# A change to a kernel

A Trainium2 kernel in raw Bass. Each change is traced through the code before it is run; then its result is given, and at the end why.

## The inputs

From the reference program:

~~~python
kernel_name = 'mk_decoder_postln_d1_seqx_r8_d62d4e'
~~~

The reference program's inputs, by name, type and shape:

~~~text
x: float32 [64, 128, 128]
ctx_768: float32 [64, 77, 96]
L0_attn_attention_mask: float32 [4, 128]
L0_attn_rel_embeddings: float32 [64, 128]
L0_attn_Wq: float32 [128, 128]
L0_attn_bq: float32 [128]
L0_attn_Wk: float32 [128, 128]
L0_attn_bk: float32 [128]
L0_attn_Wv: float32 [128, 128]
L0_attn_bv: float32 [128]
L0_attn_Wo: float32 [128, 128]
L0_attn_bo: float32 [128]
L0_attn_ln_scale: float32 [128]
L0_attn_ln_bias: float32 [128]
L0_xattn_W_d2v: float32 [128, 96]
L0_xattn_b_d2v: float32 [128]
L0_xattn_W_img: float32 [128, 128]
L0_xattn_b_img: float32 [128]
L0_xattn_W_txt: float32 [128, 128]
L0_xattn_b_txt: float32 [128]
L0_xattn_W_att0: float32 [64, 128]
L0_xattn_b_att0: float32 [64]
L0_xattn_W_att1: float32 [64, 128]
L0_xattn_b_att1: float32 [64]
L0_xattn_W_f1: float32 [512, 256]
L0_xattn_b_f1: float32 [512]
L0_xattn_W_f2: float32 [128, 512]
L0_xattn_b_f2: float32 [128]
L0_ffn_Wg: float32 [4, 128, 4]
L0_ffn_bg: float32 [4, 4]
L0_ffn_W1: float32 [4, 128, 512]
L0_ffn_b1: float32 [4, 512]
L0_ffn_W2: float32 [4, 512, 128]
L0_ffn_b2: float32 [4, 128]
~~~

## The kernel

This version passes the check below. Parts that the changes do not touch are left out, as marked.

~~~python
import math
from contextlib import ExitStack
import numpy as np
import concourse.bass as bass
from concourse import mybir
F32 = mybir.dt.float32
F16 = mybir.dt.float16
BF16 = mybir.dt.bfloat16
ALU = mybir.AluOpType
ACT = mybir.ActivationFunctionType
AX_X = mybir.AxisListType.X
AX_XY = mybir.AxisListType.XY
RMAX = bass.bass_isa.ReduceOp.max
P = 128
B, S, H = 64, 128, 128
NB = 4
NBLK = B // NB
TOK = NB * S
NH = 16
DH = H // NH
SPAN = 32
MAX_REL = 64
ATT_SCALE = -1.0 / math.sqrt(3.0 * DH)
HG = 4
UNITS = NB * NH // HG
UPB = NH // HG
NG = NH // HG
K3 = 3 * HG * DH
WIN = 2 * S - 1
ROWX = 2 * NG * 2 * NB
RPC = TOK // ROWX
# ... lines 32 to 37 stand in the diff
ACT_CHUNKS = tuple((c, f) for c in range(CHUNKS) for f in range(2) if (c, f) not in DVE_CHUNKS)
HALVES = ((0, 0), (0, 1), (1, 0))
def by_act(c):
    return sum(1 for k, f in ACT_CHUNKS if k <= c)
def by_dve(c):
    return sum(1 for k, f in DVE_CHUNKS if k <= c)
def row_x(kind, g, j, b):
    return ((kind * NG + g) * 2 + j) * NB + b
class Count:
    def __init__(self, sem, per, credit=0):
        self.sem, self.per, self.credit = sem, per, credit
    def at(self, i, n):
        return i * self.per + (n + self.credit)
def position_buckets():
    mid = SPAN // 2
    r = np.arange(-(S - 1), S)
    def bucket(rel):
        size = np.where(np.abs(rel) < mid, mid - 1, np.abs(rel)).astype(np.float64)
        log = np.ceil(np.round(np.log(size / mid) / math.log((MAX_REL - 1) / mid) * (mid - 1), 5)) + mid
        return np.where(size <= mid, size, log * np.sign(rel)).astype(int)
    c2p = np.clip(bucket(r) + SPAN, 0, 2 * SPAN - 1)
    p2c = np.clip(-bucket(-r) + SPAN, 0, 2 * SPAN - 1)
    return c2p, p2c
def runs(column):
    out, at = [], 0
    while at < len(column):
        end = at
        while end < len(column) and column[end] == column[at]:
            end += 1
        out.append((at, end - at, int(column[at])))
        at = end
    return out
def hold(eng, spare, sem, value):
    eng.wait_ge(sem, value)
    eng.sem_inc(spare, 1)
def identity(pool, tile, n, done, first):
    pool.memset(tile, 0.0).then_inc(done, 1)
    pool.wait_ge(done, first + 1)
    pool.affine_select(out=tile, in_=tile, compare_op=ALU.not_equal, fill=1.0, base=0,
                       pattern=[[-1, n]], channel_multiplier=1).then_inc(done, 1)
def bin_of(bucket):
    if bucket >= 3 * SPAN // 2:
        return bucket - SPAN
    return bucket if bucket < SPAN // 2 else None
def attention_stage(nc, held, dr, X):
    with ExitStack() as ctx:
        def sb(name, shape, dt=F32):
            return ctx.enter_context(nc.sbuf_tensor("a_" + name, shape, dt))
        def bank(name, dt=F32):
            return ctx.enter_context(nc.psum_tensor("a_" + name, [P, 512], dt))
        def sem(name):
            return held.enter_context(nc.semaphore("a_" + name))
# ... lines 90 to 98 left out
        group_mask = sb("group_mask", [P, HG])
# ... lines 100 to 104 left out
        KD = sb("KD", [P, NG, HG, NB, S], F16)
# ... lines 106 to 108 left out
        VN = sb("VN", [P, NB, NH, DH])
        V = sb("V", [P, NB, NH, DH + 1])
        T = sb("T", [P, 3, HG, S])
        nm = sb("nm", [P, 3, HG])
        E = sb("E", [P, 3, HG, S])
        ET = sb("ET", [P, 3, HG, S])
        rs = sb("rs", [P, 2, NH])
        On = sb("On", [P, 2, H])
        OT = sb("OT", [P, 2, S])
        XO, XL, R = (sb(n, [P, NB, H]) for n in ("XO", "XL", "R"))
        st = sb("st", [P, NB, 6])
        mv = sb("mv", [P, NB, 2])
        rstd = sb("rstd", [P, NB])
        flat = POS[:, :, :, :].rearrange("p f x r -> p (f x r)")
        rel, relT, pos = flat[0:2 * SPAN, 0:H], flat[:, 128:192], flat[:, 192:256]
        WkS = flat[:, 256:640].rearrange("p (g n) -> p g n", g=NG)
        PK = flat[0:K3, 640:896].rearrange("p (g n) -> p g n", g=NG)
        D = flat[0:K3, 896:1152].rearrange("p (g k n) -> p g k n", g=NG, k=2)
        c32 = flat[0:K3, 1152:1160].rearrange("p (k g) -> p k g", k=2)
        rows3 = flat[:, 1160:1172].rearrange("p (a g) -> p a g", a=3)
        col4 = flat[:, 1172:1300].rearrange("p (a n) -> p a n", a=4)
        onecol = flat[:, 1300:1332]
        term = flat[:, 1332:1335]
        flat16 = AB[:, :, :, :, :, :].rearrange("p s k g j b -> p (s k g j b)")
        Dh = flat16[0:K3, 0:256].rearrange("p (g k n) -> p g k n", g=NG, k=2)
        DS = flat16[0:K3, 256:512].rearrange("p (g k n) -> p g k n", g=NG, k=2)
        ch = flat16[0:K3, 512:520].rearrange("p (k g) -> p k g", k=2)
        cs = flat16[0:K3, 520:528].rearrange("p (k g) -> p k g", k=2)
        PS = flat16[0:K3, 1024:2048].rearrange("p (k g n) -> p k g n", k=2, g=NG)
        bh = flat16[:, 2048:4096].rearrange("p (n c) -> p n c", n=4)
        bG = [bank("G0"), bank("G1")]
        bS = [bank("S0"), bank("S1")]
        bE = [bank("E0"), bank("E1")]
        bO = bank("O")
        bM = bank("M")
        loaded, consts = sem("loaded"), sem("consts")
        tab_ps, tab, built = sem("tab_ps"), sem("tab"), sem("built")
        xb, xT_ps, xT_ok, v_ps, vn_ok, v_ok, kd_ok = (
            Count(sem(n), 1) for n in ("xb", "xT_ps", "xT_ok", "v_ps", "vn_ok", "v_ok", "kd_ok"))
        qk_ps, hi_ok, lo_ok = (Count(sem(n), 2) for n in ("qk_ps", "hi_ok", "lo_ok"))
        qn_in, kn_in = Count(sem("qn_in"), 16 * 3 * NG), Count(sem("kn_in"), 16 * 3 * NG)
        a_ps, hm_ok = Count(sem("a_ps"), TILES), Count(sem("hm_ok"), TILES)
        ab_ok = Count(sem("ab_ok"), TILES, credit=2)
        g_ps = Count(sem("g_ps"), CHUNKS)
        ga_ok = Count(sem("ga_ok"), len(ACT_CHUNKS))
        gd_ok = Count(sem("gd_ok"), len(DVE_CHUNKS))
        s_ps = Count(sem("s_ps"), UNITS)
        t_ok = Count(sem("t_ok"), UNITS, credit=2)
        e_ok = Count(sem("e_ok"), UNITS, credit=3)
        et_ps = Count(sem("et_ps"), UNITS, credit=3)
# ... lines 159 to 165 stand in the diff
        x_ok = Count(sem("x_ok"), 2)
        r_ok = Count(sem("r_ok"), 1, credit=1)
        link_s = Count(sem("link"), 7, credit=1)
        var_ok = Count(sem("var_ok"), 2)
        rstd_ok = Count(sem("rstd_ok"), 2)
        spare_pool, spare_dve, spare_sp = sem("spare_pool"), sem("spare_dve"), sem("spare_sp")
        block = ctx.enter_context(nc.Block())
        c2p_col, p2c_col = position_buckets()
        loads = [(dr["rel"], rel), (dr["Wk"], Wk[:, :]), (dr["bk"].rearrange("(p a) -> p a", a=1), bk[:, :])]
        loads += [(dr["bk"].rearrange("(g p) -> p g", g=NG), bkS[32 * a:32 * a + 32, :]) for a in range(3)]
        loads += [(dr["bq"].rearrange("(p a) -> p a", a=1), bq[:, :]), (dr["Wq"], Wq[:, :]), (dr["Wv"], Wv[:, :]),
                  (dr["bv"].rearrange("(a n) -> a n", a=1).to_broadcast([P, H]), bv_all[:, :])]
        late = [(dr["x"].rearrange("b s h -> s b h"), X[:, 0:B, :]), (dr["Wo"], Wo[:, :]),
                (dr["bo"].rearrange("(a n) -> a n", a=1).to_broadcast([P, H]), bo_all[:, :]),
                (dr["ln_scale"].rearrange("(a n) -> a n", a=1).to_broadcast([P, H]), scale_all[:, :]),
                (dr["ln_bias"].rearrange("(a n) -> a n", a=1).to_broadcast([P, H]), bias_all[:, :])]
        EARLY, LOADS = 16 * len(loads), 16 * (len(loads) + len(late))
        @block.sync
        def _(sp):
            def stack_queries(i, nxt):
                if nxt:
                    hold(sp, spare_sp, a_ps.sem, a_ps.at(i, TILES))
                    hold(sp, spare_sp, kd_ok.sem, kd_ok.at(i, 1))
                hold(sp, spare_sp, lo_ok.sem, lo_ok.at(i, 2 * nxt + 1))
                for g in range(NG):
                    for a, src in enumerate((QH, QH, QL)):
                        sp.dma_start(QN[32 * a:32 * a + 32, g, :, :].rearrange("p s b -> p (s b)"),
                                     src[32 * g:32 * g + 32, :]).then_inc(qn_in.sem, 16)
            def stack_keys(i, nxt):
                hold(sp, spare_sp, lo_ok.sem, lo_ok.at(i, 2 * nxt + 2))
                for g in range(NG):
                    for a, src in enumerate((KH, KL, KH)):
                        sp.dma_start(KN[32 * a:32 * a + 32, g, :, :].rearrange("p s b -> p (s b)"),
                                     src[32 * g:32 * g + 32, :]).then_inc(kn_in.sem, 16)
            with nc.allow_non_contiguous_dma(reason="bias columns, once"):
                for src, dst in loads + late:
                    sp.dma_start(dst, src).then_inc(loaded, 16)
            def body(i):
                stack_queries(i, 1)
                stack_keys(i, 1)
            stack_queries(0, 0)
            stack_keys(0, 0)
            body(0)
            with sp.Fori(1, NBLK - 1) as i:
                body(i)
        @block.gpsimd
        def _(pool):
            def copy_block(i, nxt):
# ... lines 214 to 217 left out
            def residuals(i):
                hold(pool, spare_pool, link_s.sem, link_s.at(i, 0))
# ... lines 220 to 223 left out
            def spread_keys(i, nxt):
                if nxt:
                    hold(pool, spare_pool, s_ps.sem, s_ps.at(i, UNITS))
# ... lines 227 to 229 left out
                for h in range(HG):
# ... lines 231 to 233 left out
            def values_out(i, nxt):
                if nxt:
                    hold(pool, spare_pool, pv.sem, pv.at(i, UNITS))
                hold(pool, spare_pool, vn_ok.sem, vn_ok.at(i, 1 + nxt))
                pool.tensor_copy(V[:, :, :, 0:DH], VN[:, :, :, :]).then_inc(v_ok.sem, 1)
# ... lines 239 to 247 left out
            const(pool.affine_select(out=rows3, in_=rows3, compare_op=ALU.is_ge, fill=0.0, base=0,
                                     pattern=[[-32, 3], [-DH, HG]], channel_multiplier=1))
            const(pool.affine_select(out=rows3, in_=rows3, compare_op=ALU.is_ge, fill=0.0, base=DH - 1,
                                     pattern=[[32, 3], [DH, HG]], channel_multiplier=-1))
# ... lines 252 to 265 left out
            const(pool.memset(V[:, :, :, DH:DH + 1], 1.0))
# ... lines 267 to 277 left out
            def body(i, first=False, last=False):
                if not last:
                    copy_block(i, 1)
                if not first:
# ... lines 282 to 286 left out
            body(0, first=True)
            with pool.Fori(1, NBLK - 1) as i:
                body(i)
            body(NBLK - 1, last=True)
            powers(NBLK - 1)
        @block.tensor
        def _(pe):
            def transposes(i, nxt):
                pe.wait_ge(xb.sem, xb.at(i, 1 + nxt))
                if nxt:
                    pe.wait_ge(r_ok.sem, r_ok.at(i, 0))
# ... lines 298 to 303 left out
                pe.matmul(bG[1][:, :], Wk[:, :], xT[:, :, :], start=True, stop=True).then_inc(qk_ps.sem, 1)
            def project_v(i, nxt):
                for b in range(NB):
                    last = pe.matmul(bM[:, b * S:(b + 1) * S], xT[:, :, b], Wv[:, :], start=True, stop=True)
                last.then_inc(v_ps.sem, 1)
            def bucket_tile(i, nxt, n):
                kind, g, j = n // (2 * NG), n // 2 % NG, n % 2
                if n < 2:
                    pe.wait_ge(lo_ok.sem, lo_ok.at(i, 2 * nxt + n + 1))
                else:
                    pe.wait_ge(ab_ok.sem, ab_ok.at(i, TILES * nxt + n - 1))
                if n == 0:
                    pe.wait_ge(qn_in.sem, qn_in.at(i, qn_in.per * (1 + nxt)))
                if n == 2 * NG:
                    pe.wait_ge(kn_in.sem, kn_in.at(i, kn_in.per * (1 + nxt)))
                pe.matmul(bG[n % 2][:, :], table[:, g, kind, j, :], (QN, KN)[kind][:, g, :, :],
                          start=True, stop=True).then_inc(a_ps.sem, 1)
            def position_chunk(i, nxt, c):
                banks = (bG, bS)[c % 2]
                if c == 0:
                    pe.wait_ge(ab_ok.sem, ab_ok.at(i, TILES * (1 + nxt)))
                if c == 1 and nxt:
                    pe.wait_ge(t_ok.sem, t_ok.at(i, UNITS))
                if c >= 2:
                    pe.wait_ge(ga_ok.sem, ga_ok.at(i, ga_ok.per * nxt + by_act(c - 2)))
                    pe.wait_ge(gd_ok.sem, gd_ok.at(i, gd_ok.per * nxt + by_dve(c - 2)))
                for r in range(RPC):
                    at = c * RPC + r
                    for f in range(2):
                        last = pe.matmul(banks[f][:, r * ROWX:(r + 1) * ROWX], window[64 * f:64 * f + 64, at:at + S],
                                         AB[64 * f:64 * f + 64, at, :, :, :, :], start=True, stop=True)
                last.then_inc(g_ps.sem, 1)
            def scores(i, u):
                b, g = u // UPB, u % UPB
                pe.wait_ge(t_ok.sem, t_ok.at(i, u - 1))
                dst = bS[u % 2]
                pe.matmul(dst[:, :], QS[0:K3, g, b, :], KD[0:K3, g, :, b, :], start=True, stop=False,
                          skip_group_check=True)
                for h in range(HG):
                    last = pe.matmul(dst[:, h * S:(h + 1) * S], POS[:, h // 2, row_x(0, g, h % 2, b), :], ident[:, :],
                                     start=False, stop=h == HG - 1, is_transpose=True, skip_group_check=True)
                last.then_inc(s_ps.sem, 1)
            def exp_transposes(i, w):
                pe.wait_ge(e_ok.sem, e_ok.at(i, w + 1))
                pe.wait_ge(et_ok.sem, et_ok.at(i, w - 1))
                for h in range(HG):
                    last = pe.transpose(bE[w % 2][:, h * S:(h + 1) * S], E[:, w % 3, h, :], ident[:, :])
                last.then_inc(et_ps.sem, 1)
            def weighted_values(i, w):
# ... lines 353 to 363 stand in the diff
            def out_transpose(i, b, last):
                pe.wait_ge(on_ok.sem, on_ok.at(i, b + 1))
                if b == 0 and not last:
                    pe.wait_ge(vn_ok.sem, vn_ok.at(i, 2))
                if b == 0 and last:
                    pe.wait_ge(r_ok.sem, r_ok.at(i, 0))
                pe.transpose(bM[:, b * S:(b + 1) * S], On[:, b % 2, :], ident[:, :]).then_inc(ot_ps.sem, 1)
            def out_project(i, b):
                pe.wait_ge(ot_ok.sem, ot_ok.at(i, b + 1))
                pe.matmul(bM[:, b * H:(b + 1) * H], OT[:, b % 2, :], Wo[:, :], start=True, stop=True)\
                    .then_inc(w_ps.sem, 1)
            pe.wait_ge(consts, CONSTS)
            pe.wait_ge(loaded, LOADS)
            pe.sem_inc(et_ps.sem, et_ps.credit)
            pe.sem_inc(pv.sem, pv.credit)
            pe.sem_inc(ot_ps.sem, ot_ps.credit)
            pe.sem_inc(w_ps.sem, w_ps.credit)
            pe.transpose(bO[:, 0:2 * SPAN], rel, ident[0:2 * SPAN, 0:2 * SPAN]).then_inc(tab_ps, 1)
            transposes(0, 0)
            pe.wait_ge(tab, 2)
            pe.matmul(bO[:, 64:64 + 2 * SPAN], Wk[:, :], relT, start=True, stop=True)
            for g in range(NG):
                last = pe.matmul(bE[0][0:K3, g * 64:(g + 1) * 64], WkS[:, g, :], relT, start=True, stop=True)
            last.then_inc(tab_ps, 1)
            pe.wait_ge(tab, 5)
            project_qk(0, 0)
            project_v(0, 0)
            pe.wait_ge(tab, TAB)
            for n in range(2 * NG):
                kind, g = n // NG, n % NG
                last = pe.matmul((bS + bE)[n // 2][:, n % 2 * 256:n % 2 * 256 + 256], PS[:, kind, g, :],
                                 table[0:K3, g, kind, :, :], start=True, stop=True)
            last.then_inc(tab_ps, 1)
            pe.wait_ge(built, BUILT)
            for n in range(TILES):
                bucket_tile(0, 0, n)
            for c in range(CHUNKS):
                position_chunk(0, 0, c)
            def body(i, last=False):
                pe.wait_ge(ga_ok.sem, ga_ok.at(i, ga_ok.per))
                pe.wait_ge(gd_ok.sem, gd_ok.at(i, gd_ok.per))
                pe.wait_ge(kd_ok.sem, kd_ok.at(i, 1))
                for u in range(UNITS + TAIL):
                    if u < UNITS:
                        scores(i, u)
                    if 0 <= u - 2 < UNITS:
                        exp_transposes(i, u - 2)
                    if 0 <= u - 4 < UNITS:
# ... lines 412 to 421 left out
                    if u >= 8 and (u - 8) % UPB == 0:
                        out_transpose(i, (u - 8) // UPB, last)
                    if u >= 9 and (u - 9) % UPB == 0:
                        out_project(i, (u - 9) // UPB)
                    if u >= UNITS and not last:
                        for c in (2 * (u - UNITS), 2 * (u - UNITS) + 1):
                            position_chunk(i, 1, c)
            body(0)
            with pe.Fori(1, NBLK - 1) as i:
                body(i)
            body(NBLK - 1, last=True)
# ... lines 433 to 436 left out
        def _(act):
# ... lines 438 to 452 left out
            def evacuate(i, nxt, c):
                if (c, 0) in ACT_CHUNKS or (c, 1) in ACT_CHUNKS:
                    act.wait_ge(g_ps.sem, g_ps.at(i, CHUNKS * nxt + c + 1))
# ... lines 456 to 463 left out
            def exponentials(i, u):
                act.wait_ge(t_ok.sem, t_ok.at(i, u + 1))
                act.wait_ge(et_ps.sem, et_ps.at(i, u - 2))
                for h in range(HG):
# ... lines 468 to 484 left out
            for c in range(CHUNKS):
                evacuate(0, 0, c)
            def body(i, last=False):
                for u in range(UNITS + TAIL):
# ... lines 489 to 493 left out
                    if 0 <= u - 3 < UNITS:
# ... lines 495 to 498 left out
                    if u < UNITS:
                        exponentials(i, u)
                    if u >= 8 and (u - 8) % UPB == 0:
                        out_columns(i, (u - 8) // UPB)
                    if u >= UNITS and not last:
                        if u == UNITS:
                            act.wait_ge(t_ok.sem, t_ok.at(i, UNITS))
                        for c in (2 * (u - UNITS), 2 * (u - UNITS) + 1):
                            evacuate(i, 1, c)
            body(0)
            with act.Fori(1, NBLK - 1) as i:
                body(i)
            body(NBLK - 1, last=True)
        @block.vector
        def _(dve):
            def low_half(i, nxt, n):
                dve.wait_ge(hi_ok.sem, hi_ok.at(i, 2 * nxt + n + 1))
                if nxt:
                    done = (qn_in, kn_in)[n]
                    dve.wait_ge(done.sem, done.at(i, done.per))
                dve.scalar_tensor_tensor((QL, KL)[n][:, :], bG[n][:, :], (bq, bk)[n][:, :], (QH, KH)[n][:, :],
                                         ALU.add, ALU.subtract).then_inc(lo_ok.sem, 1)
            def values_in(i, nxt):
                dve.wait_ge(v_ps.sem, v_ps.at(i, 1 + nxt))
                if nxt:
                    dve.wait_ge(v_ok.sem, v_ok.at(i, 1))
                dve.tensor_tensor(VN[:, :, :, :].rearrange("p b h d -> p b (h d)"),
                                  bM[:, :].rearrange("p (b n) -> p b n", b=NB),
                                  bv_all[:, :].rearrange("p (a n) -> p a n", a=1).to_broadcast([P, NB, H]),
                                  ALU.add).then_inc(vn_ok.sem, 1)
            def split_rows(i, nxt, n):
                kind, g, j = n // (2 * NG), n // 2 % NG, n % 2
                dve.wait_ge(hm_ok.sem, hm_ok.at(i, TILES * nxt + n + 1))
                if n == 0 and nxt:
                    dve.wait_ge(g_ps.sem, g_ps.at(i, CHUNKS))
                dve.tensor_tensor(AB[:, :, kind, g, j, :], bG[n % 2][:, :].rearrange("p (s b) -> p s b", b=NB),
                                  HM[:, n % 2, :].rearrange("p (s b) -> p s b", b=NB), ALU.subtract)\
                    .then_inc(ab_ok.sem, 1)
            def evacuate(i, nxt, c):
                for f in range(2):
                    if (c, f) in DVE_CHUNKS:
                        dve.wait_ge(g_ps.sem, g_ps.at(i, CHUNKS * nxt + c + 1))
                        dst, src = spread_rows((bG, bS), c, f)
                        dve.tensor_copy(dst, src).then_inc(gd_ok.sem, 1)
            def add_positions(i, u):
                b, g = u // UPB, u % UPB
                hold(dve, spare_dve, s_ps.sem, s_ps.at(i, u + 1))
                hold(dve, spare_dve, e_ok.sem, e_ok.at(i, u - 2))
                for h in range(HG):
                    last = dve.tensor_tensor_reduce(out=T[:, u % 3, h, :], in0=bS[u % 2][:, h * S:(h + 1) * S],
                                                    in1=POS[:, h // 2, row_x(1, g, h % 2, b), :], scale=1.0,
                                                    scalar=3.0e38, op0=ALU.add, op1=ALU.min,
                                                    accum_out=nm[:, u % 3, h:h + 1])
# ... lines 552 to 558 stand in the diff
                dve.tensor_tensor(On[:, b % 2, :].rearrange("p (h d) -> p h d", h=NH), o[:, :, 0:DH],
                                  rs[:, b % 2, :].rearrange("p (h a) -> p h a", a=1).to_broadcast([P, NH, DH]),
                                  ALU.mult).then_inc(on_ok.sem, 1)
            def statistics(i, k, n):
                for b in range(NB):
                    last = dve.bn_stats(st[:, b, :], R[:, b, :])
                last.then_inc(link_s.sem, 1)
                hold(dve, spare_dve, link_s.sem, link_s.at(i, n + 1))
                for b in range(NB):
                    last = dve.bn_aggr(mv[:, b, :], st[:, b, :])
                last.then_inc(link_s.sem, 1)
                dve.wait_ge(link_s.sem, link_s.at(i, n + 2))
                dve.tensor_scalar(rstd[:, :], mv[:, :, 1], (1e-7, 1e-5)[k], None, ALU.add).then_inc(var_ok.sem, 1)
            def output_sum(i):
                dve.wait_ge(w_ps.sem, w_ps.at(i, NB))
                hold(dve, spare_dve, x_ok.sem, x_ok.at(i, 2))
                dve.tensor_tensor(R[:, :, :], bM[:, :].rearrange("p (b h) -> p b h", b=NB), XO[:, :, :],
                                  ALU.add).then_inc(r_ok.sem, 1)
                dve.wait_ge(r_ok.sem, r_ok.at(i, 1))
                statistics(i, 0, 0)
            def first_norm(i):
                for b in range(NB):
                    last = dve.scalar_tensor_tensor(R[:, b, :], R[:, b, :], mv[:, b, 0:1], scale_all[:, :],
                                                    ALU.subtract, ALU.mult)
                last.then_inc(link_s.sem, 1)
                dve.wait_ge(link_s.sem, link_s.at(i, 3))
                dve.wait_ge(rstd_ok.sem, rstd_ok.at(i, 1))
                for b in range(NB):
                    last = dve.scalar_tensor_tensor(R[:, b, :], R[:, b, :], rstd[:, b:b + 1], XL[:, b, :],
                                                    ALU.mult, ALU.add)
                last.then_inc(link_s.sem, 1)
                dve.wait_ge(link_s.sem, link_s.at(i, 4))
                statistics(i, 1, 4)
            def second_norm(i):
                dve.wait_ge(rstd_ok.sem, rstd_ok.at(i, 2))
                for b in range(NB):
                    last = dve.tensor_scalar(X[:, bass.ds(i * NB + b, 1), :], R[:, b, :], mv[:, b, 0:1],
                                             rstd[:, b:b + 1], ALU.subtract, ALU.mult)
                last.then_inc(link_s.sem, 1)
                hold(dve, spare_dve, link_s.sem, link_s.at(i, 7))
            n = 0
            def step(*instructions):
                nonlocal n
                n += 1
                instructions[-1].then_inc(tab, 1)
                dve.wait_ge(tab, n)
            dve.sem_inc(t_ok.sem, t_ok.credit)
            dve.sem_inc(ab_ok.sem, ab_ok.credit)
            dve.sem_inc(on_ok.sem, on_ok.credit)
            dve.sem_inc(r_ok.sem, r_ok.credit)
            dve.sem_inc(link_s.sem, link_s.credit)
            dve.wait_ge(consts, CONSTS)
            dve.wait_ge(loaded, LOADS)
            for a in range(3):
                last = dve.tensor_copy(WkS[:, :, 32 * a:32 * a + 32], Wk[:, :].rearrange("p (g n) -> p g n", g=NG))
            step(last)
            dve.wait_ge(tab_ps, 1)
            step(dve.tensor_copy(relT, bO[:, 0:2 * SPAN]))
            dve.wait_ge(tab_ps, 2)
            dve.tensor_scalar(pos, bO[:, 64:64 + 2 * SPAN], bk[:, :], None, ALU.add)
            for g in range(NG):
                last = dve.tensor_scalar(PK[:, g, :], bE[0][0:K3, g * 64:(g + 1) * 64], bkS[:, g:g + 1], None, ALU.add)
            step(last)
            dve.tensor_scalar(bq[:, :], bq[:, :], pos[:, P2C_MID:P2C_MID + 1], ATT_SCALE, ALU.add, ALU.mult)
            step(dve.tensor_tensor(bk[:, :], bk[:, :], pos[:, C2P_MID:C2P_MID + 1], ALU.add))
            step(dve.tensor_scalar(Wq[:, :], Wq[:, :], ATT_SCALE, None, ALU.mult))
            def centre(bucket, width):
                return PK[:, :, bucket:bucket + 1].to_broadcast([K3, NG, width])
            hs = SPAN // 2
            dve.tensor_tensor(D[:, :, 0, 0:hs], PK[:, :, 0:hs], centre(C2P_MID, hs), ALU.subtract)
            dve.tensor_tensor(D[:, :, 0, hs:], PK[:, :, 3 * hs:], centre(C2P_MID, hs), ALU.subtract)
            dve.tensor_tensor(D[:, :, 1, 0:hs + 1], PK[:, :, 0:hs + 1], centre(P2C_MID, hs + 1), ALU.subtract)
            dve.tensor_tensor(D[:, :, 1, hs + 1:], PK[:, :, 3 * hs + 1:], centre(P2C_MID, hs - 1), ALU.subtract)
            dve.tensor_scalar(c32[:, 0, :], PK[:, :, P2C_MID], -ATT_SCALE, None, ALU.mult)
            step(dve.tensor_scalar(c32[:, 1, :], PK[:, :, C2P_MID], -1.0, None, ALU.mult))
            step(dve.tensor_scalar(D[:, :, 1, :], D[:, :, 1, :], ATT_SCALE, None, ALU.mult))
            dve.tensor_copy(Dh, D)
            dve.tensor_copy(ch, c32)
            dve.tensor_reduce(onecol, col4.rearrange("p a n -> p n a"), AX_X, ALU.add)
            step(dve.tensor_reduce(group_mask[:, :], rows3.rearrange("p a g -> p g a"), AX_X, ALU.add))
            for k in range(2):
                dve.scalar_tensor_tensor(DS[:, :, k, :], Dh[:, :, k, :], term[0:K3, k:k + 1], D[:, :, k, :],
                                         ALU.mult, ALU.add)
                last = dve.scalar_tensor_tensor(cs[:, k, :], ch[:, k, :], term[0:K3, 1 - k:2 - k], c32[:, k, :],
                                                ALU.mult, ALU.add)
            step(last)
            for k in range(2):
                dve.tensor_copy(PS[:, k, :, K3:K3 + 2], cs[:, k, :].rearrange("p (g a) -> p g a", a=1)
                                .to_broadcast([K3, NG, 2]))
            for f in range(2):
                for j in range(2):
                    for twice in range(2):
                        at = 64 * f + 32 * twice
                        for k in range(2):
                            last = dve.tensor_scalar(table[0:K3, :, k, j, at:at + 32], DS[:, :, k, :],
                                                     group_mask[0:K3, 2 * f + j:2 * f + j + 1], None, ALU.mult)
            step(last)
            assert n == TAB
            dve.memset(window[:, :], 0.0).then_inc(built, 1)
            dve.wait_ge(built, 1)
            for at, width, bucket in runs(c2p_col[::-1]):
                k = bin_of(bucket)
                if k is not None:
                    last = dve.tensor_copy(window[:, at:at + width], onecol[:, k:k + 1].to_broadcast([P, width]))
            last.then_inc(built, 1)
            dve.wait_ge(tab_ps, 3)
            for m in range(4):
                last = dve.tensor_scalar(bh[K3:P, m, :], (bS + bE)[m][K3:P, :], term[K3:P, 2:3], None, ALU.mult)
            last.then_inc(built, 1)
            dve.wait_ge(built, 3)
            for m in range(4):
                kind, g = m // 2, m % 2 * 2
                last = dve.tensor_tensor(table[K3:P, g:g + 2, kind, :, :].rearrange("p g j n -> p g (j n)"),
                                         (bS + bE)[m][K3:P, :].rearrange("p (g n) -> p g n", g=2),
                                         bh[K3:P, m, :].rearrange("p (g n) -> p g n", g=2), ALU.subtract)
            last.then_inc(built, 1)
            for k in range(2):
                low_half(0, 0, k)
            values_in(0, 0)
            dve.wait_ge(built, BUILT)
            for k in range(TILES):
                split_rows(0, 0, k)
            for c in range(CHUNKS):
                evacuate(0, 0, c)
            def body(i, first=False, last=False):
                for u in range(UNITS + TAIL):
                    if u >= 8 and (u - 8) % UPB == 0 and (u - 8) // UPB < NB:
                        softmax_outputs(i, (u - 8) // UPB)
                    if u < UNITS:
                        add_positions(i, u)
                    if u == 1 and not last:
                        low_half(i, 1, 0)
                        low_half(i, 1, 1)
                    if u == 2 and not last:
                        values_in(i, 1)
                    if u == 3 and not first:
                        first_norm(i - 1)
                    if u == 5 and not first:
                        second_norm(i - 1)
                    for k in range(2 * (u - 6), 2 * (u - 6) + 2):
                        if 0 <= k < TILES and not last:
                            split_rows(i, 1, k)
                    if u >= UNITS and not last:
                        for c in (2 * (u - UNITS), 2 * (u - UNITS) + 1):
                            evacuate(i, 1, c)
                    if u == UNITS + TAIL - 2:
                        output_sum(i)
            body(0, first=True)
            with dve.Fori(1, NBLK - 1) as i:
                body(i)
            body(NBLK - 1, last=True)
            first_norm(NBLK - 1)
            second_norm(NBLK - 1)
CTX, DIN = 77, 96
CB4 = NB * CTX
PITCH = 80
MAGIC = 12582912.0
FFN = 512
OC = FFN // P
EMB_SCALE = 1.0 / math.sqrt(H)
QUANT = ("d2v", "img", "txt", "att0", "att1", "f1", "f2")
def cross_attention_stage(nc, held, dr, X, CUR):
    used = []
    with ExitStack() as ctx:
        def sb(name, shape, dt=F32):
            return ctx.enter_context(nc.sbuf_tensor("b_" + name, shape, dt))
        def bank(name, dt=F32):
            return ctx.enter_context(nc.psum_tensor("b_" + name, [P, 2048 // mybir.dt.size(dt)], dt))
        def sem(name):
            used.append(ctx.enter_context(nc.semaphore("b_" + name)))
            return used[-1]
        VIS = sb("VIS", [P, B, CTX])
        IMG = sb("IMG", [P, B, CTX])
        KT = [VIS, sb("KT1", [P, B, CTX])]
        shape = {"d2v": (P, 1, DIN), "img": (P, 1, H), "txt": (P, 1, H), "att0": (H // 2, 1, H),
                 "att1": (H // 2, 1, H), "f1": (P, OC, 2 * H), "f2": (P, 1, FFN)}
        def views(tile, dt):
            flat, at, out = tile[:, :, :].rearrange("p b c -> p (b c)"), 0, {}
            if dt != F32:
                flat = flat.bitcast(dt)
            for n in QUANT:
                m, c, k = shape[n]
                out[n] = flat[0:m, at:at + c * k].rearrange("p (c k) -> p c k", c=c)
                at += c * k
            return out
        Wn, Wt, Wb = views(VIS, F32), views(IMG, F32), views(KT[1], BF16)
        QT = {"d2v": sb("QTd2v", [P, 1, P], BF16), "img": sb("QTimg", [P, 1, P], BF16),
              "txt": sb("QTtxt", [P, 1, P], BF16), "att0": sb("QTatt0", [P, 1, P], BF16),
              "att1": sb("QTatt1", [P, 1, P], BF16), "f1": sb("QTf1", [P, 2, FFN], BF16),
              "f2": sb("QTf2", [P, OC, P], BF16)}
        col = {n: sb("c" + n, [P, 1]) for n in ("d2v", "img", "txt", "att0", "att1")}
        bf1 = sb("bf1", [P, OC])
        att_all = sb("att_all", [P, 2, H // 2])
        bf2_all = sb("bf2_all", [P, H])
        wsum = sb("wsum", [P, 7])
        wscale, whalf, wneg = (sb(n, [P, 7]) for n in ("wscale", "whalf", "wneg"))
        ones = sb("ones", [P, P])
        identb = sb("identb", [P, P], BF16)
        ident = sb("ident", [P, P])
        QN = ("ctx", "vis", "img", "x", "cat", "h")
        am, gm, qs, qi = (sb(n, [P, 6]) for n in ("am", "gm", "qs", "qi"))
        sc = sb("sc", [P, 7])
        C = CUR[:, 0:B * DIN].rearrange("p (b d) -> p b d", b=B)
        KV = [sb(f"KV{l}", [P, B, H // 2]) for l in range(2)]
# ... lines 763 to 898 left out
        def linear_pass(tag, q, src, src_rows, width, transposed, weight, dst):
            r_ok, q_ok, t_ps, t_ok, m_ps = (Count(sem(tag + n), 4) for n in ("r_ok", "q_ok", "t_ps", "t_ok", "m_ps"))
            m_ok = Count(sem(tag + "m_ok"), 4, credit=4)
            cols = NB * width
            with nc.Block() as block:
                @block.vector
                def _(dve):
                    with dve.Fori(0, NBLK // 4) as i:
                        for j in range(4):
                            hold(dve, spare_dve, m_ok.sem, m_ok.at(i, j - 3))
                            dve.tensor_scalar(r32[0:src_rows, j, 0:cols].rearrange("p (b d) -> p b d", b=NB),
                                              src[0:src_rows, bass.ds((i * 4 + j) * NB, NB), :],
                                              qi[0:src_rows, q:q + 1], MAGIC, ALU.mult, ALU.add).then_inc(r_ok.sem, 1)
                        for j in range(4):
                            dve.wait_ge(r_ok.sem, r_ok.at(i, j + 1))
# ... lines 914 to 916 left out
                def _(pe):
                    with pe.Fori(0, NBLK // 4) as i:
# ... lines 919 to 937 left out
                def _(act):
                    jw = QUANT.index(weight)
                    act.sem_inc(m_ok.sem, m_ok.credit)
                    with act.Fori(0, NBLK // 4) as i:
# ... lines 942 to 969 left out
        r_ok, q_ok, m_ps = (Count(sem("k_" + n), 4) for n in ("r_ok", "q_ok", "m_ps"))
        m_ok, kv_ok = Count(sem("k_m_ok"), 4, credit=2), Count(sem("k_kv_ok"), 4, credit=4)
        with nc.Block() as block:
            @block.vector
            def _(dve):
                dve.sem_inc(kv_ok.sem, kv_ok.credit)
                with dve.Fori(0, NBLK // 4) as i:
                    for j in range(4):
                        dve.tensor_scalar(r32[:, j, 0:CB4].rearrange("p (b d) -> p b d", b=NB),
                                          IMG[:, bass.ds((i * 4 + j) * NB, NB), :],
                                          qi[:, 2:3], MAGIC, ALU.mult, ALU.add).then_inc(r_ok.sem, 1)
                    for j in range(4):
                        dve.wait_ge(r_ok.sem, r_ok.at(i, j + 1))
# ... lines 983 to 993 left out
            def _(pe):
                with pe.Fori(0, NBLK // 4) as i:
# ... lines 996 to 1008 left out
            def _(act):
                act.sem_inc(m_ok.sem, m_ok.credit)
                with act.Fori(0, NBLK // 4) as i:
# ... lines 1012 to 1028 left out
        r_ok, q_ok, t_ps, t_ok, f_ps, f_ok = (Count(sem("t_" + n), 4) for n in
                                              ("r_ok", "q_ok", "t_ps", "t_ok", "f_ps", "f_ok"))
# ... lines 1031 to 1033 left out
        with nc.Block() as block:
            @block.gpsimd
            def _(pool):
                with pool.Fori(0, NBLK // 4) as i:
# ... lines 1038 to 1048 left out
            def _(dve):
                with dve.Fori(0, NBLK // 4) as i:
                    for j in range(4):
                        dve.tensor_scalar(r32[:, j, :].rearrange("p (b d) -> p b d", b=NB),
                                          X[:, bass.ds((i * 4 + j) * NB, NB), :],
                                          qi[:, 3:4], MAGIC, ALU.mult, ALU.add).then_inc(r_ok.sem, 1)
                    for j in range(4):
                        dve.wait_ge(r_ok.sem, r_ok.at(i, j + 1))
# ... lines 1057 to 1088 left out
            def _(pe):
                with pe.Fori(0, NBLK // 4) as i:
# ... lines 1091 to 1126 left out
            def _(act):
                with act.Fori(0, NBLK // 4) as i:
# ... lines 1129 to 1155 left out
        with nc.Block() as block:
            @block.vector
            def _(dve):
# ... lines 1159 to 1167 left out
                with dve.Fori(0, NBLK // 2) as i:
# ... lines 1169 to 1175 left out
            def _(pe):
                pe.wait_ge(quant, 5)
                with pe.Fori(0, NBLK // 2) as i:
# ... lines 1179 to 1192 left out
        h_ps, hr_ok, r_ok, q_ok = (Count(sem("y_" + n), 2 * OC, credit=c) for n, c in
                                   (("h_ps", 0), ("hr_ok", OC), ("r_ok", 0), ("q_ok", 0)))
# ... lines 1195 to 1197 left out
        with nc.Block() as block:
            @block.gpsimd
            def _(pool):
                with pool.Fori(0, NBLK // 2) as i:
# ... lines 1202 to 1205 left out
            def _(pe):
                def hidden_chunks(i, nxt):
                    for n in range(2 * OC):
                        hold(pe, spare_act, hr_ok.sem, hr_ok.at(i, 2 * OC * nxt + n + 1 - OC))
                        blk = ((i + 1) & (NBLK // 2 - 1)) * 2 + n // OC if nxt else n // OC
# ... lines 1211 to 1213 left out
                with pe.Fori(0, NBLK // 2) as i:
# ... lines 1215 to 1229 left out
            def _(act):
# ... lines 1231 to 1240 left out
                with act.Fori(0, NBLK // 2) as i:
# ... lines 1242 to 1249 left out
            def _(dve):
                with dve.Fori(0, NBLK // 2) as i:
                    for j in range(2):
                        for oc in range(OC):
                            n = j * OC + oc + 1
                            dve.wait_ge(hr_ok.sem, hr_ok.at(i, n))
                            dve.tensor_scalar(HR[:, j, oc, :], HR[:, j, oc, :], qi[:, 5:6], MAGIC,
                                              ALU.mult, ALU.add).then_inc(r_ok.sem, 1)
                            dve.wait_ge(r_ok.sem, r_ok.at(i, n))
# ... lines 1259 to 1295 left out
PAIRED = NBLK // 2
def experts_stage(nc, held, dr, CUR):
    with ExitStack() as ctx:
        def sb(name, shape, dt=F32):
            return ctx.enter_context(nc.sbuf_tensor("c_" + name, shape, dt))
        def bank(name, dt=F32):
            return ctx.enter_context(nc.psum_tensor("c_" + name, [P, 2048 // mybir.dt.size(dt)], dt))
        def sem(name):
            return held.enter_context(nc.semaphore("c_" + name))
# ... lines 1305 to 1340 left out
        with nc.Block() as block:
# ... lines 1342 to 1356 left out
            def _(dve):
# ... lines 1358 to 1361 left out
                for stage in range(3):
                    for full, hi, lo, dims in parts:
                        f, h, l = ((t[tuple([slice(None)] * dims)] for t in (full, hi, lo)))
# ... lines 1365 to 1377 left out
        def pairs(name, credit=0):
            return Count(sem(name), 2, credit)
        def groups(name, credit=0):
            return Count(sem(name), GROUPS, credit)
        def chunks(name, credit=0):
# ... lines 1383 to 1587 left out
def output_stage(nc, held, X, CUR, out):
    with ExitStack() as ctx:
        def sb(name, shape, dt=F32):
            return ctx.enter_context(nc.sbuf_tensor("d_" + name, shape, dt))
        def sem(name):
            return held.enter_context(nc.semaphore("d_" + name))
# ... lines 1594 to 1597 left out
        O = sb("O", [P, 2, NB, H])
# ... lines 1599 to 1703 left out
~~~

## The check

Each version is built for the chip and then run in the instruction-level simulator with its race detector on. The run must end, and the outputs must be finite and agree with the reference within bounds. A version can fail by a data race, a semaphore race, a deadlock, NaN or inf, wrong values, a read of memory that it has not written, or a refusal by the build. The simulator fills memory that was never written with NaN and refuses most reads of bytes that still belong to an earlier tile.

## Change 1, to the kernel above

~~~diff
--- before.py
+++ after.py
@@ -32,6 +32,7 @@
 CHUNKS = S // RPC
 TILES = 4 * NG
 TAIL = CHUNKS // 2
+OCOLS = NH * (DH + 1)
 C2P_MID, P2C_MID = 47, 17
 CONSTS, TAB, BUILT = 20, 10, 4
 DVE_CHUNKS = tuple((c, 1) for c in range(CHUNKS) if c % 4 != 3)
@@ -159,7 +160,7 @@
         et_ok = Count(sem("et_ok"), UNITS, credit=2)
         pv = Count(sem("pv"), UNITS, credit=3)
         rs_ok = Count(sem("rs_ok"), NB)
-        on_ok = Count(sem("on_ok"), NB, credit=1)
+        on_ok = Count(sem("on_ok"), NB, credit=2)
         ot_ps = Count(sem("ot_ps"), NB, credit=2)
         ot_ok = Count(sem("ot_ok"), NB)
         w_ps = Count(sem("w_ps"), NB, credit=2)
@@ -353,11 +354,11 @@
                 b, g = w // UPB, w % UPB
                 pe.wait_ge(et_ok.sem, et_ok.at(i, w + 1))
                 if g == 0:
-                    pe.wait_ge(on_ok.sem, on_ok.at(i, b))
+                    pe.wait_ge(on_ok.sem, on_ok.at(i, b - 1))
                     if b == 0:
                         pe.wait_ge(v_ok.sem, v_ok.at(i, 1))
                 for h in range(HG):
-                    at = (g * HG + h) * (DH + 1)
+                    at = b % 2 * OCOLS + (g * HG + h) * (DH + 1)
                     last = pe.matmul(bO[:, at:at + DH + 1], ET[:, w % 3, h, :], V[:, b, g * HG + h, :],
                                      start=True, stop=True)
                 last.then_inc(pv.sem, 1)
@@ -552,7 +553,7 @@
                 last.then_inc(t_ok.sem, 1)
             def softmax_outputs(i, b):
                 dve.wait_ge(pv.sem, pv.at(i, UPB * (b + 1)))
-                o = bO[:, 0:NH * (DH + 1)].rearrange("p (h e) -> p h e", h=NH)
+                o = bO[:, b % 2 * OCOLS:(b % 2 + 1) * OCOLS].rearrange("p (h e) -> p h e", h=NH)
                 dve.reciprocal(rs[:, b % 2, :], o[:, :, DH]).then_inc(rs_ok.sem, 1)
                 dve.wait_ge(rs_ok.sem, rs_ok.at(i, b + 1))
                 dve.wait_ge(ot_ps.sem, ot_ps.at(i, b - 1))
~~~

### Trace

1. The diff, hunk by hunk.
- Hunk 1 adds `OCOLS = NH * (DH + 1)` = 16 × 9 = 144.
- Hunk 2 raises the credit of `on_ok` from 1 to 2.
- Hunk 3 changes the wait in `weighted_values` to `on_ok.at(i, b - 1)` and shifts the `bO` columns by `b % 2 * OCOLS`.
- Hunk 4 makes `softmax_outputs` read `bO[:, b % 2 * OCOLS:(b % 2 + 1) * OCOLS]`.

2. Shapes. `bO` is `[P, 512]` fp32, 2 KiB per partition, one bank. Even b uses columns 0 to 143, odd b 144 to 287. The last write has `at` = 144 + 15 × 9 = 279, ending at 288, inside 512. No allocation is added. The VectorE reads still take one PSUM input and write SBUF.

3. Who writes the new columns before the first read? `softmax_outputs(0, 1)` waits `pv.at(0, 8)` = 8 + 3 = 11, that is 8 increments beyond the credit of 3. Those cover w = 0 to 7, and w = 4 to 7 write heads 0 to 15 at columns 144 to 287. Every byte read is written first. All matmuls carry `start=True, stop=True`, so nothing accumulates across the halves.

4. The credit. `Count.at` returns `i * per + (n + credit)`, and `dve.sem_inc(on_ok.sem, on_ok.credit)` posts the same credit, now 2. A wait on `at(i, n)` therefore means 4i + n real increments from the `On` multiply. `out_transpose` waits `on_ok.at(i, b + 1)`: value 3 for i = 0, b = 0, which is one real increment, the same as before. That reader of `On` keeps its meaning.

5. The changed wait, `pe.wait_ge(on_ok.sem, on_ok.at(i, b - 1))`, needs 4i + b − 1 real increments.
- i = 0, b = 0: value 1, met by the credit.
- i = 0, b = 1: value 2, met by the credit, no real increment. The old line needed one.
- i = 0, b = 2: value 3, batch 0 read out.
- i = 7, b = 0: value 29, 27 real, batch 2 of block 6 done.
- i = 15, b = 3: value 64, 62 real, batch 1 of block 15 done.
Each wait covers the last reader of the same half, batch b − 2, so no address is overwritten early. The waits are only weaker in real terms, so no new cycle arises.

6. Does the other half matter? Both halves lie in one bank, on all 128 partitions. The Trainium skill, page "PSUM — Partial Sum Buffer", states that two engines on the same bank and quadrant at once collide even at different columns, and that guarding must go by bank, not address. The question is whether anything still orders TensorE's writes for batch 1 against VectorE's reads of batch 0.

7. VectorE side, block 0. At u = 8 `softmax_outputs(0, 0)` runs first, before `add_positions(0, 8)`. It waits `pv.at(0, 4)`, w = 0 to 3 done, then `reciprocal` reads `o[:, :, DH]` and the multiply reads `o[:, :, 0:DH]`, both in `bO`.

8. TensorE side. The call of `weighted_values` stands under `if 0 <= u - 4 < UNITS:` in lines that are left out. By that condition w = 4 (b = 1, g = 0) falls at u = 8, before `out_transpose(i, 0, last)`, which is printed later in the same trip. The printed waits ahead of it at u = 8:
- `scores(0, 8)`: `t_ok.at(0, 7)`, `add_positions` up to u = 6.
- `exp_transposes(0, 6)`: `e_ok.at(0, 7)` and `et_ok.at(0, 5)`; `exponentials(0, 6)` needs only `t_ok.at(0, 7)`.
- `weighted_values(0, 4)`: `et_ok.at(0, 5)` and the credit-met `on_ok`.
None of these reaches VectorE's u = 8. The first TensorE wait on a real `on_ok` increment is in `out_transpose(0, 0)`, after the writes to columns 144 to 179.

9. The reverse order is absent too: VectorE waits on `pv` 7, while w = 4 raises it to 8. So the four matmuls into `bO[:, 144:180]` and the two reads of `bO[:, 0:144]` are unordered. They may overlap in time. The old `on_ok.at(i, b)` was the line that held them apart. The same gap returns at w = 8 and 12 and in every block.

10. Remaining places. At a block edge, `out_transpose(i, 3)` at u = 20 waits for all four increments of block i, so w = 0 of the next block is ordered after the last read. The setup uses of `bO[:, 0:128]` and the `rs`, `On` slots are untouched.

11. Weighing. Addresses, bounds, initialisation and counts close. The fault is the missing order between TensorE writes and VectorE reads on bank `bO`, present on every schedule from block 0, u = 8. The forecast is a PSUM bank conflict, reported as a data race; a pass would need a detector that goes by address only.

Verdict before the run: it fails with a data race (chance of passing: 14 in 100).

### Result

The version failed with a data race.

~~~text
PsumBankConflict: PSUM bank conflict (core 0): DVE READ(a_O) and the earlier PE WRITE(a_O) both use PSUM bank 6, partitions 0-31, and nothing orders them: the earlier instruction is PE instruction #403 and engine DVE is only synchronized with PE instructions through #390.
Prior Instruction I-856 :  PE Matmult out=[dt.float32@a_O_set+171:[[512, 128], [1, 9]]] in=[dt.float32@a_V_set+171:[[576, 128], [1, 9]], dt.float32@a_ET_set+896:[[1536, 128], [1, 128]]] start_tensor_calc=True stop_tensor_calc=True tile_size=(128, 128) tile_position=(0, 0)  update:S[a_pv]++1
Current Instruction I-3533 : DVE Reciprocal wait:S[a_pv]>=7 out=[dt.float32@a_rs_set:[[32, 128], [1, 16]]] in=[dt.float32@a_O_set+8:[[512, 128], [9, 16]]]  update:S[a_rs_ok]++1
~~~

## Why change 1 failed

Another version passed the same check. Against the failing version (the hunks that bear on the fault; 4 others are left out):

~~~diff
--- before.py
+++ after.py
@@ -160,7 +160,7 @@
         et_ok = Count(sem("et_ok"), UNITS, credit=2)
         pv = Count(sem("pv"), UNITS, credit=3)
         rs_ok = Count(sem("rs_ok"), NB)
-        on_ok = Count(sem("on_ok"), NB, credit=2)
+        on_ok = Count(sem("on_ok"), NB, credit=1)
         ot_ps = Count(sem("ot_ps"), NB, credit=2)
         ot_ok = Count(sem("ot_ok"), NB)
         w_ps = Count(sem("w_ps"), NB, credit=2)
@@ -354,11 +354,11 @@
                 b, g = w // UPB, w % UPB
                 pe.wait_ge(et_ok.sem, et_ok.at(i, w + 1))
                 if g == 0:
-                    pe.wait_ge(on_ok.sem, on_ok.at(i, b - 1))
+                    pe.wait_ge(on_ok.sem, on_ok.at(i, b))
                     if b == 0:
                         pe.wait_ge(v_ok.sem, v_ok.at(i, 1))
                 for h in range(HG):
-                    at = b % 2 * OCOLS + (g * HG + h) * (DH + 1)
+                    at = (g * HG + h) * (DH + 1)
                     last = pe.matmul(bO[:, at:at + DH + 1], ET[:, w % 3, h, :], V[:, b, g * HG + h, :],
                                      start=True, stop=True)
                 last.then_inc(pv.sem, 1)
@@ -553,17 +553,23 @@
                 last.then_inc(t_ok.sem, 1)
             def softmax_outputs(i, b):
                 dve.wait_ge(pv.sem, pv.at(i, UPB * (b + 1)))
-                o = bO[:, b % 2 * OCOLS:(b % 2 + 1) * OCOLS].rearrange("p (h e) -> p h e", h=NH)
+                o = bO[:, 0:NH * (DH + 1)].rearrange("p (h e) -> p h e", h=NH)
                 dve.reciprocal(rs[:, b % 2, :], o[:, :, DH]).then_inc(rs_ok.sem, 1)
                 dve.wait_ge(rs_ok.sem, rs_ok.at(i, b + 1))
                 dve.wait_ge(ot_ps.sem, ot_ps.at(i, b - 1))
                 dve.tensor_tensor(On[:, b % 2, :].rearrange("p (h d) -> p h d", h=NH), o[:, :, 0:DH],
                                   rs[:, b % 2, :].rearrange("p (h a) -> p h a", a=1).to_broadcast([P, NH, DH]),
                                   ALU.mult).then_inc(on_ok.sem, 1)
-            def statistics(i, k, n):
+            def sums(i, k):
+                if k:
+                    dve.wait_ge(link_s.sem, link_s.at(i, 4))
+                else:
+                    dve.wait_ge(r_ok.sem, r_ok.at(i, 1))
                 for b in range(NB):
                     last = dve.bn_stats(st[:, b, :], R[:, b, :])
                 last.then_inc(link_s.sem, 1)
+            def variances(i, k):
+                n = 4 * k
                 hold(dve, spare_dve, link_s.sem, link_s.at(i, n + 1))
                 for b in range(NB):
                     last = dve.bn_aggr(mv[:, b, :], st[:, b, :])
~~~

The message names the pair. The matmul writes `a_O_set+171`, which is `at` = 144 + 3 × 9: b = 1, g = 0, h = 3, the last matmul of w = 4. The `reciprocal` reads `a_O_set+8` for b = 0 after `pv` reaches 7 (credit 3, plus w = 0 to 3). The columns are disjoint, but `bO` is `[P, 512]` fp32, one bank.

The cause is `pe.wait_ge(on_ok.sem, on_ok.at(i, b - 1))`. For i = 0, b = 1 it asks for 2, which the credit alone meets, so w = 4 starts without waiting for `softmax_outputs(0, 0)`. VectorE is synchronized with TensorE only through #390, and the write is #403. In the passing kernel `on_ok.at(i, b)` required one real increment from the `On` multiply, which is itself the second read of `bO` and follows the `reciprocal` through the wait on `rs_ok`.

The rule comes from the Trainium skill, page "PSUM — Partial Sum Buffer", and the message agrees: two engines on one bank and quadrant collide even at disjoint columns. A chip would be harmed where the accesses overlap: a collision error and mostly wrong reads (not run).

The passing version restores `on_ok.at(i, b)`, a real cure by ordering. The credit cancels in `Count.at`, and by the code the column offsets alone neither cause nor remove the conflict (not run apart; the passing version takes them back together with the wait).

The trace in hindsight. The forecast was right. Steps 6 to 9 decided it: both halves share one bank, and the wait for b = 1 is met by the credit. One detail of step 8 is false: `exponentials(0, 6)` does not need only `t_ok.at(0, 7)`, it also waits `et_ps.at(0, 4)`; that count comes from TensorE, so the conclusion of the step stands. The values 1, 2, 3, 29 and 64 in step 5 recount correctly, and column 171 lies in the range `bO[:, 144:180]` of step 9. Step 8 placed `weighted_values` at u = 8 from a condition whose body is left out, and took `et_ok` without its printed producer; the message confirms w = 4 against the read waiting on `pv` 7. The doubt in step 11 is settled: the detector goes by bank. The overlap in time guessed in step 9 is not run.

To carry over. When a PSUM tile is double-buffered by column halves and the writer's wait is relaxed by one step, check whether both halves lie in one 2 KiB bank on the same partitions; if so, the writes to one half and the other engine's reads of the other half must still be ordered.
